# A change to a kernel

A Trainium2 kernel in raw Bass. Each change is traced through the code before it is run; then its result is given, and at the end why.

## The inputs

From the reference program:

~~~python
kernel_name = 'mk_sandwich_d1_jaxref_r8_4fcaf9'
~~~

The reference program's inputs, by name, type and shape:

~~~text
L0_attn_x: float32 [32, 256, 128]
L0_attn_in_proj_w: float32 [128, 512]
L0_attn_conv_w: float32 [256, 1, 3]
L0_attn_conv_b: float32 [256]
L0_attn_x_proj_w: float32 [256, 288]
L0_attn_dt_proj_w: float32 [256, 256]
L0_attn_dt_proj_b: float32 [256]
L0_attn_out_proj_w: float32 [256, 128]
L0_attn_A_log: float32 [256, 16]
L0_attn_D_param: float32 [256]
L0_ffn_gate_w: float32 [16, 128]
L0_ffn_Wg: float32 [16, 256, 128]
L0_ffn_Wu: float32 [16, 256, 128]
L0_ffn_Wd: float32 [16, 128, 256]
L0_ffn_Ws_g: float32 [256, 128]
L0_ffn_Ws_u: float32 [256, 128]
L0_ffn_Ws_d: float32 [128, 256]
~~~

## The kernel

This version passes the check below. Parts that the changes do not touch are left out, as marked.

~~~python
from contextlib import ExitStack
import numpy as np
import concourse.bass as bass
from concourse import mybir
F32 = mybir.dt.float32
BF16 = mybir.dt.bfloat16
ALU = mybir.AluOpType
ACT = mybir.ActivationFunctionType
AX = mybir.AxisListType
P = 128
EPS = 1e-5
LOG = "natural_log"
LOG_EXP = "natural_log_exp_and_others"
def build(nc, a, out):
    B, S, DM = a["x"].shape
    TOK = B * S
    TILES = TOK // P
# ... lines 18 to 21 left out
    PAIRS = B // 2
    N = 2 * S
    CH = N // P
# ... lines 25 to 30 left out
    with ExitStack() as top:
        def sb(name, shape, dt=F32, ctx=top):
            return ctx.enter_context(nc.sbuf_tensor(name, shape, dt))
        def sem(name, ctx=top):
            return ctx.enter_context(nc.semaphore(name))
        X = sb("X", [P, TILES, DM])
        ident = sb("ident", [P, P])
# ... lines 38 to 41 left out
        eps = sb("eps", [P, 1])
        xhT = sb("xhT", [P, B, S + 2])
        O = xhT[:, :, 0:S].rearrange("p b (c d) -> p b c d", d=DM)
        x_back = [sem(f"x_back{i}") for i in range(2)]
        mamba(nc, a, X, xhT, O, ident, stats, mv, lnv, rstd, eps, x_v, bc_rows, x_back,
              dict(B=B, S=S, DM=DM, TILES=TILES, DI=DI, H2=H2, NG=NG, NSP=NSP, PAIRS=PAIRS, N=N,
                   CH=CH, STEPS=STEPS, ITEMS=ITEMS, SPI=SPI))
        experts(nc, a, X, O, xhT, ident, eps, out_v, x_back, dict(B=B, S=S, DM=DM, TILES=TILES))
def mamba(nc, a, X, xhT, O, ident, stats, mv, lnv, rstd, eps, x_v, bc_rows, x_back, k):
    B, S, DM, TILES, DI, H2, NG = (k[n] for n in ("B", "S", "DM", "TILES", "DI", "H2", "NG"))
    NSP, PAIRS, N, CH, STEPS, ITEMS, SPI = (
# ... lines 53 to 55 left out
    SP1 = S + 2
    with ExitStack() as ctx:
        def sb(name, shape, dt=F32):
            return ctx.enter_context(nc.sbuf_tensor(name, shape, dt))
        def sem(name):
            return ctx.enter_context(nc.semaphore(name))
        w_z = sb("w_z", [P, DI])
        w_conv = sb("w_conv", [P, 3, DI])
        conv_b = sb("conv_b", [P, H2])
        w_delta = sb("w_delta", [P, 2, DI])
# ... lines 66 to 71 stand in the diff
        zeros = sb("zeros", [P, 2 * SPI, 1])
        skip_diag = sb("skip_diag", [P, H2, P])
        fold = sb("fold", [P, 64])
        uz = sb("uz", [P, 2, 4, N])
        dd = sb("dd", [P, 2, H2, N])
        delta, absx = dd[:, 0], dd[:, 1]
        relux = sb("relux", [P, H2, N])
        logx = sb("logx", [P, H2, N])
        dup = sb("dup", [P, 2, 2, H2, 2, N])
        bcf = sb("bcf", [32, N])
# ... lines 82 to 84 left out
        da = ctx.enter_context(nc.psum_tensor("da", [P, 3, SPI, N], F32))
        yp = ctx.enter_context(nc.psum_tensor("yp", [P, N], F32))
# ... lines 87 to 93 left out
        tp = da[:, 0:2].rearrange("p k s n -> p (k s) n")
        wp = da[:, 2]
        QT, QP = TILES // 4, PAIRS // 4
        small = [(w_u, "w_u"), (w_z[:], "w_z"), (conv_b[:], "conv_b"), (w_xdT, "w_xdT"), (w_dt, "w_dt"),
                 (w_bc[:], "w_bc"), (dt_b[:], "dt_b"), (w_out[:], "w_out"), (decay[:], "a_log"), (dskip[:], "dskip")]
        SMALL = 16 * len(small)
        x_in = [sem(f"x_in{i}") for i in range(4)]
        w_loaded = sem("w_loaded")
        conv_loaded = sem("conv_loaded")
        id_zero = sem("id_zero")
        id_ready = sem("id_ready")
        pads_ready = sem("pads_ready")
# ... lines 106 to 111 stand in the diff
        wd_ready = sem("wd_ready")
        stats_ready = sem("stats_ready")
        mv_ready = sem("mv_ready")
        ln_ready = sem("ln_ready")
        rstd_ready = sem("rstd_ready")
# ... lines 117 to 139 left out
        c_in = [[sem(f"c_in{i}{half}") for half in range(2)] for i in range(2)]
# ... lines 141 to 144 left out
        before = BEFORE.index
# ... lines 146 to 176 left out
        def soft(m):
# ... lines 178 to 183 left out
        def _(pe):
            def project(stage, m, par, no):
# ... lines 186 to 194 left out
                elif stage in (Z0, Z1):
                    h = stage - Z0
                    last = nc.tensor.matmul(mp[:].rearrange("p (b t) -> p b t", b=2),
                                            w_z[:, h * P:(h + 1) * P],
                                            xhT[:, bass.ds(2 * m, 2), 1:S + 1], start=True, stop=True)
                elif stage in (DELTA0, DELTA1):
# ... lines 201 to 203 left out
                        last = nc.tensor.matmul(mp[:], w_delta[:, c, h * P:(h + 1) * P], u[:, c, :],
                                                start=(c == 0), stop=(c == 1))
                elif stage == BC:
                    for c in range(2):
                        last = nc.tensor.matmul(mp[0:32, :], w_bc[:, c, :], u[:, c, :], start=(c == 0), stop=(c == 1))
# ... lines 209 to 214 stand in the diff
                        last = nc.tensor.matmul(mp[:, c * DM:(c + 1) * DM], uz[:, par, h, c * P:(c + 1) * P],
                                                w_out[:, h, :], start=(h == 0), stop=(h == 1))
                last.then_inc(mp_ready, 1)
            def sums(m, par, step):
                h, q = step // 4, step % 4
                if q == 0:
                    if not (is_at(m, 0) and h == 0):
                        pe.wait_ge(gate_done, 2 * m + h)
                    nc.tensor.matmul(yp[:], skip_diag[:, h, :], uz[:, 1 - par, 2 + h, :], start=True, stop=False,
# ... lines 224 to 240 left out
            def turn(q):
                for n in range(QP * q, QP * q + QP):
                    pe.wait_ge(xh_ready, CH * (n + 1))
                    if n >= 4:
                        pe.wait_ge(tp_free, n - 3)
                    for c in range(CH):
                        last = nc.tensor.transpose(tp[:, n % 4, c * P:(c + 1) * P], xh[:, n % 4, c, :], ident[:])
                    last.then_inc(tp_ready, 1)
# ... lines 249 to 275 left out
            def body(n, par, uses, first, last):
# ... lines 277 to 296 left out
        def _(act):
# ... lines 298 to 302 left out
            def decays(n, par, uses, first, last, i):
# ... lines 304 to 317 left out
                src = dup[:, par, 0, h, g, :].rearrange("p (b t) -> p b t", b=2)
                for s in range(SPI):
                    col = (2 * h + g) * NSP + s0 + s
                    ins = nc.scalar.activation(factors[:, s, :].rearrange("p (b t) -> p b t", b=2)[:, :, 1:S], src[:, :, 1:S],
                                               ACT.Exp, scale=decay[:, col:col + 1])
                ins.then_inc(da_ready, 1)
            def evacuate(stage, m, par, no):
# ... lines 325 to 356 left out
            def inverse(part, t0, t1):
                act.wait_ge(mv_ready, t1)
                nc.scalar.activation(lnv[:, t0:t1], mv[:, t0:t1, 1], ACT.Ln, bias=eps[:, 0:1]).then_inc(ln_ready, 1)
                act.wait_ge(ln_ready, part + 1)
                nc.scalar.activation(rstd[:, t0:t1], lnv[:, t0:t1], ACT.Exp, scale=-0.5).then_inc(rstd_ready, 1)
            def turned(q):
                for n in range(QP * q, QP * q + QP):
                    act.wait_ge(tp_ready, n + 1)
                    nc.scalar.activation(xhT[:, 2 * n:2 * n + 2, 1:S + 1], tp[:, n % 4, :].rearrange("p (b t) -> p b t", b=2),
                                         ACT.Copy).then_inc(tp_free, 1)
# ... lines 367 to 398 left out
            def body(n, par, uses, first, last):
# ... lines 400 to 437 left out
        def _(pool):
# ... lines 439 to 452 left out
            def body(n, par, uses, first, last):
# ... lines 454 to 474 left out
        def _(dve):
# ... lines 476 to 480 left out
            def lost(m):
                dve.wait_ge(sp_log, m + 1)
                nc.vector.scalar_tensor_tensor(soft(m), soft(m), -1.0, absx, ALU.add, ALU.subtract).then_inc(sp_lost, 1)
# ... lines 484 to 487 left out
            def gate(n, par, h):
# ... lines 489 to 491 left out
                nc.vector.tensor_tensor(uz[:, par, h, :], yp[:], uz[:, par, h, :], ALU.mult).then_inc(gate_done, 1)
            def statistics(t0, t1):
                for t in range(t0, t1):
                    nc.vector.bn_stats(stats[:, t, :], X[:, t, :]).then_inc(stats_ready, 1)
                for t in range(t0, t1):
                    dve.wait_ge(stats_ready, t + 1)
                    nc.vector.bn_aggr(mv[:, t, :], stats[:, t, :]).then_inc(mv_ready, 1)
            def norm(q):
                for n in range(QP * q, QP * q + QP):
                    if n >= 4:
                        dve.wait_ge(tp_ready, n - 3)
                    for c in range(CH):
                        t = CH * n + c
                        nc.vector.tensor_scalar(xh[:, n % 4, c, :], X[:, t, :], mv[:, t, 0:1], rstd[:, t:t + 1],
                                                ALU.subtract, ALU.mult).then_inc(xh_ready, 1)
            nc.vector.memset(eps[:], EPS).then_inc(eps_ready, 1)
            dve.wait_ge(x_in[0], 16)
# ... lines 509 to 514 stand in the diff
            dve.wait_ge(id_ready, 1)
            for h in range(H2):
                nc.vector.tensor_scalar(skip_diag[:, h, :], ident[:], dskip[:, h:h + 1], None, ALU.mult).then_inc(skip_ready, 1)
            nc.vector.tensor_scalar(neg_ident[:], ident[:], -1.0, None, ALU.mult).then_inc(skip_ready, 1)
            nc.vector.tensor_tensor(fold[:], ident[:, 0:64], ident[:, 64:P], ALU.add).then_inc(skip_ready, 1)
            dve.wait_ge(rstd_ready, 1)
            norm(0)
            dve.wait_ge(exp_ready, 1)
            nc.vector.tensor_scalar(decay[:], decay[:], -1.0, None, ALU.mult).then_inc(decay_ready, 1)
# ... lines 524 to 532 left out
            def body(n, par, uses, first, last):
                for i in range(ITEMS):
# ... lines 535 to 538 left out
                    nc.vector.tensor_tensor_scan(to.rearrange("p s t -> p (s t)"), factors.rearrange("p s t -> p (s t)"),
                                                 ring.rearrange("p s t -> p (s t)"),
                                                 0.0, ALU.mult, ALU.add).then_inc(scan_done, 1)
# ... lines 542 to 560 left out
        def _(sp):
            def spread(m, par, uses):
# ... lines 563 to 605 left out
            for i in range(2):
                half = slice(i * TILES // 2, (i + 1) * TILES // 2)
                sp.wait_ge(hc_dve, DVE_C * (PAIRS - 1 + i))
                sp.wait_ge(hc_pool, POOL_C * (PAIRS - 1 + i))
                sp.dma_start(X[:, half, :], x_v[:, half, :]).then_inc(x_back[i], 16)
def experts(nc, a, X, O, xhT, ident, eps, out_v, x_back, k):
    B, S, DM, TILES = (k[n] for n in ("B", "S", "DM", "TILES"))
    E, F = a["wgT"].shape[1:]
    CAP = int(S * 2.0 / E)
    FH = F // P
    PAIRS, N, CH = B // 2, 2 * S, 2 * S // P
    GB = P // E
    GROUPS = B // GB
    SLOTS = E * CAP
    EG = SLOTS // P
    Y = O
    with ExitStack() as ctx:
        def sb(name, shape, dt=F32, c=ctx):
            return c.enter_context(nc.sbuf_tensor(name, shape, dt))
        def ps(name, shape, c):
            return c.enter_context(nc.psum_tensor(name, shape, F32))
        def sems(c, *names):
            return [c.enter_context(nc.semaphore(n)) for n in names]
        mvf = sb("mvf", [P, TILES, 2])
        rstdf = sb("rstdf", [P, TILES])
        gate_wT = sb("gate_wT", [P, E])
        wsgT = sb("wsgT", [P, F])
        wsuT = sb("wsuT", [P, F])
        wsdT = sb("wsdT", [P, FH, DM])
        mask_e = sb("mask_e", [P, E])
        mask_b = sb("mask_b", [P, GB])
        pick_b = sb("pick_b", [P, GB, P], BF16)
        row_t = sb("row_t", [P, S])
        col_t = sb("col_t", [P, 2])
        idx_x = sb("idx_x", [P, GROUPS, SLOTS], BF16)
        slot_i = sb("slot_i", [P, EG, GROUPS, GB])
        slot_w = sb("slot_w", [P, EG, GROUPS, GB])
        def normed(dve, dst, t):
            return nc.vector.tensor_scalar(dst, X[:, bass.ds(t, 1), :], mvf[:, bass.ds(t, 1), 0], rstdf[:, bass.ds(t, 1)],
                                           ALU.subtract, ALU.mult)
        with ExitStack() as c:
# ... lines 647 to 663 stand in the diff
            scores = sb("scores", [P, 2, B, E], c=c)
            rest = sb("rest", [P, GROUPS, 2, S], c=c)
            L = sb("L", [P, TILES, E], c=c)
            best = sb("best", [P, GROUPS, CAP], c=c)
# ... lines 668 to 699 stand in the diff
                nc.gpsimd.iota(i_p[:], pattern=[[P, 2]], base=0, channel_multiplier=1).then_inc(iota_ready, 1)
                pool.wait_ge(ones_set, 2)
                nc.gpsimd.affine_select(out=mask_b[:], in_=mask_b[:], compare_op=ALU.is_ge, fill=0.0, base=0,
                                        pattern=[[-E, GB]], channel_multiplier=1).then_inc(masks_ready, 1)
                pool.wait_ge(masks_ready, 1)
                nc.gpsimd.affine_select(out=mask_b[:], in_=mask_b[:], compare_op=ALU.is_ge, fill=0.0, base=E - 1,
                                        pattern=[[E, GB]], channel_multiplier=-1).then_inc(masks_ready, 1)
                for n in range(GB):
                    if n:
# ... lines 709 to 865 stand in the diff
                nc.vector.reciprocal(den[:], den[:]).then_inc(soft, 1)
                dve.wait_ge(soft, 4)
                lv = L[:].rearrange("p (b c) e -> p c b e", c=2)
                dv = den[:].rearrange("p (b c) -> p c b", c=2)
# ... lines 870 to 897 stand in the diff
                dve.wait_ge(sl_out, 2)
# ... lines 899 to 973 stand in the diff
        w_in = sems(ctx, *(f"we{i}" for i in range(WB)))
        def load_weights(sp, n, par):
            for tile, name in zip(weights, ("wgT", "wuT", "wdT")):
                sp.dma_start(tile[:, par], a[name][:, bass.ds(n, 1)]).then_inc(w_in[par], 16)
        gather(nc, XG, normed, idx_x, pick_b, col_t, load_weights, k)
        XO = XG[:].rearrange("p (g e) b c -> p g (e b c)", g=EG).rearrange("p g (b d) -> p g b d", d=DM)
        first_out = sb("first_out", [P, 1, B, DM])
        run_experts(nc, XG, XO, first_out, weights, w_in, load_weights)
        scatter(nc, X, Y, [first_out[:, 0]] + [XO[:, g] for g in range(EG - 1)], row_t, slot_i, slot_w, eps, out_v, k)
def by_two(eng, count, body, tail=1):
# ... lines 984 to 989 left out
def is_at(n, *values):
    return isinstance(n, int) and n in values
def gather(nc, XG, normed, idx_x, pick_b, col_t, load_weights, k):
    E, B, CAP = XG.shape[1:]
    SLOTS, GB, DM = E * CAP, pick_b.shape[1], k["DM"]
    with ExitStack() as c:
        def sb(name, shape, dt=F32):
            return c.enter_context(nc.sbuf_tensor(name, shape, dt))
# ... lines 998 to 1002 left out
        xp = c.enter_context(nc.psum_tensor("xp", [P, 2, SLOTS], F32))
        ip_ready, ib_ready, hot_ready, xt_ready, hi_ready, rest_ready, mid_ready, low_ready, xp_ready, xp_free = [
            c.enter_context(nc.semaphore(n + "_g")) for n in (
# ... lines 1006 to 1009 left out
        def _(sp):
# ... lines 1011 to 1013 left out
        def _(pe):
# ... lines 1015 to 1019 left out
            def take(n, par):
# ... lines 1021 to 1024 left out
                for h in range(2):
                    parts = x_hi[:, bass.ds(n, 1), h, :], x_lo[:, par, 0, h, :], x_lo[:, par, 1, h, :]
                    for i, part in enumerate(parts):
                        mm = nc.tensor.matmul(xp[:, par], part, hot[:, par, h, :], start=(h + i == 0), stop=(h + i == 3))
# ... lines 1029 to 1045 left out
        def _(act):
# ... lines 1047 to 1059 left out
            def body(n, par):
                if not is_at(n, B - 2, B - 1):
                    index_copy(n + 2, par)
                    middle(n + 2, par)
                if not is_at(n, B - 4, B - 3, B - 2, B - 1):
                    high(n + 4)
                act.wait_ge(xp_ready, n + 1)
                nc.scalar.activation(XG[:, :, bass.ds(n, 1), :], xp[:, par].rearrange("p (e c) -> p e c", e=E), ACT.Copy
                                     ).then_inc(xp_free, 1)
# ... lines 1069 to 1077 left out
        def _(dve):
# ... lines 1079 to 1081 left out
            def body(n, par):
                dve.wait_ge(ib_ready, n + 1)
                if not is_at(n, 0, 1):
                    dve.wait_ge(xp_ready, n - 1)
                for h in range(2):
                    mark = nc.vector.tensor_scalar(hot[:, par, h, :], ib[:, par], col_t[:, h:h + 1], None, ALU.is_equal)
                mark.then_inc(hot_ready, 1)
                if not is_at(n, B - 4, B - 3, B - 2, B - 1):
                    norms(n + 4)
# ... lines 1091 to 1094 left out
        def _(pool):
            def rest(n):
# ... lines 1097 to 1102 left out
            def body(n, par):
                if not is_at(n, B - 2, B - 1):
                    low(n + 2, par)
                if not is_at(n, B - 4, B - 3, B - 2, B - 1):
                    rest(n + 4)
# ... lines 1108 to 1114 left out
def run_experts(nc, XG, XO, first_out, weights, w_in, load_weights):
    E, B, CAP = XG.shape[1:]
    wg, wu, wd = weights
    FH = wd.shape[2]
    CB = B // 2
    M = CB * CAP
    DM = wd.shape[3]
# ... lines 1122 to 1124 left out
        def sb(name, shape):
            return c.enter_context(nc.sbuf_tensor(name, shape, F32))
        gl, hx = sb("glx", [P, FH, M]), sb("hx", [P, 2, FH, M])
        gp = c.enter_context(nc.psum_tensor("gpx", [P, FH, M], F32))
        up = c.enter_context(nc.psum_tensor("upx", [P, FH, M], F32))
        dp = c.enter_context(nc.psum_tensor("dpx", [P, 2, M], F32))
        gp_ready, up_ready, gl_ready, hx_ready, dp_ready, dp_free = [
            c.enter_context(nc.semaphore(n)) for n in ("gpx_ready", "upx_ready", "glx_ready", "hx_ready", "dpx_ready", "dpx_free")]
# ... lines 1133 to 1150 left out
            def down(n, par, chunk):
                k = 2 * n + chunk
                pe.wait_ge(hx_ready, FH * k + FH)
                if not is_at(k, 0, 1):
                    pe.wait_ge(dp_free, k - 1)
                for q in range(M // P):
                    for h in range(FH):
                        mm = nc.tensor.matmul(dp[:, chunk, q * DM:(q + 1) * DM], hx[:, chunk, h, q * P:(q + 1) * P],
                                              wd[:, par, h, :], start=(h == 0), stop=(h == FH - 1))
                mm.then_inc(dp_ready, 1)
# ... lines 1161 to 1176 left out
            def gelus(k):
                for h in range(FH):
                    act.wait_ge(gp_ready, FH * k + h + 1)
                    if not is_at(k, 0):
                        act.wait_ge(hx_ready, FH * (k - 1) + h + 1)
                    nc.scalar.activation(gl[:, h], gp[:, h], ACT.Gelu).then_inc(gl_ready, 1)
# ... lines 1183 to 1205 left out
            def body(k, par):
                for h in range(FH):
                    dve.wait_ge(gl_ready, FH * k + h + 1)
                    dve.wait_ge(up_ready, FH * k + h + 1)
                    if not is_at(k, 0, 1):
                        dve.wait_ge(dp_ready, k - 1)
                    nc.vector.tensor_tensor(hx[:, par, h], gl[:, h], up[:, h], ALU.mult).then_inc(hx_ready, 1)
# ... lines 1213 to 1215 left out
    S, DM, TILES = k["S"], k["DM"], k["TILES"]
    B, EG = k["B"], len(made)
    G4, GB = 4, B // 4
# ... lines 1219 to 1224 left out
        def sb(name, shape):
            return c.enter_context(nc.sbuf_tensor(name, shape, F32))
# ... lines 1227 to 1229 left out
        st, part = sb("st5", [P, TILES, 6]), sb("part5", [P, 3, TILES])
        mean, lnv, rstd, shift = [sb(n, [P, TILES]) for n in ("mean5", "lnv5", "rstd5", "shift5")]
        yp = c.enter_context(nc.psum_tensor("yss", [P, 2, 512], F32))
# ... lines 1233 to 1314 left out
            def norm(g):
                for t in range(2 * GB * g, 2 * GB * (g + 1) - AT):
                    yt = Y[:, t // 2, t % 2, :]
                    nc.vector.tensor_scalar(yt, yt, mean[:, t:t + 1], rstd[:, t:t + 1], ALU.subtract, ALU.mult
                                            ).then_inc(n_dve, 1)
# ... lines 1320 to 1359 left out
    DI, E, F, D = i["attn_out_proj_w"].shape[0], *i["ffn_Wg"].shape
# ... lines 1361 to 1385 left out
~~~

## The check

Each version is built for the chip and then run in the instruction-level simulator with its race detector on. The run must end, and the outputs must be finite and agree with the reference within bounds. A version can fail by a data race, a semaphore race, a deadlock, NaN or inf, wrong values, a read of memory that it has not written, or a refusal by the build. The simulator fills memory that was never written with NaN and refuses most reads of bytes that still belong to an earlier tile.

## Change 1, to the kernel above

~~~diff
--- before.py
+++ after.py
@@ -66,6 +66,7 @@
         w_bc = sb("w_bc", [P, 2, 32])
         dt_b = sb("dt_b", [P, H2])
         w_out = sb("w_out", [P, 2, DM])
+        w_mean = sb("w_mean", [P, 2])
         decay = sb("decay", [P, NG * NSP])
         dskip = sb("dskip", [P, H2])
         neg_ident = sb("neg_ident", [P, P])
@@ -106,6 +107,7 @@
         eps_ready = sem("eps_ready")
         exp_ready = sem("exp_ready")
         decay_ready = sem("decay_ready")
+        centred = sem("centred")
         wc_ready = sem("wc_ready")
         skip_ready = sem("skip_ready")
         wp_ready = sem("wp_ready")
@@ -209,6 +211,8 @@
                 last.then_inc(mp_ready, 1)
             def output(m, par, no):
                 pe.wait_ge(mp_free, no)
+                if is_at(m, 0):
+                    pe.wait_ge(centred, 4)
                 pe.wait_ge(gate_done, 2 * m + 2)
                 for c in range(CH):
                     for h in range(H2):
@@ -509,6 +513,12 @@
             statistics(0, QT)
             dve.wait_ge(w_loaded, SMALL)
             nc.vector.tensor_scalar(decay[:], decay[:], 60.0, None, ALU.min).then_inc(decay_ready, 1)
+            nc.vector.tensor_reduce(w_mean[:], w_out[:], AX.X, ALU.add).then_inc(centred, 1)
+            dve.wait_ge(centred, 1)
+            nc.vector.tensor_scalar(w_mean[:], w_mean[:], 1.0 / DM, None, ALU.mult).then_inc(centred, 1)
+            dve.wait_ge(centred, 2)
+            for c in range(2):
+                nc.vector.tensor_scalar(w_out[:, c, :], w_out[:, c, :], w_mean[:, c:c + 1], None, ALU.subtract).then_inc(centred, 1)
             dve.wait_ge(conv_loaded, 16)
             nc.vector.tensor_tensor(w_conv[:], conv_rows, w_u.unsqueeze(1).broadcast_to([P, 3, DI]), ALU.mult
                                     ).then_inc(wc_ready, 1)
@@ -647,17 +657,16 @@
             G4 = 4
             GP, GT = PAIRS // G4, TILES // G4
             st = sb("st", [P, TILES, 6], c=c)
-            mvo = sb("mvo", [P, TILES, 2], c=c)
+            var_o = sb("var_o", [P, TILES], c=c)
             part = sb("part", [P, 2, TILES], c=c)
             lno = sb("lno", [P, 2, TILES], c=c)
             rstdo = sb("rstdo", [P, TILES], c=c)
             i_t = sb("i_t", [P, S], mybir.dt.int32, c=c)
             i_p = sb("i_p", [P, 2], mybir.dt.int32, c=c)
             xf = sb("xf", [P, 2, CH, DM], c=c)
-            hT = sb("hT", [P, GP, N], c=c)
             gl = sb("gl", [P, FH, N], c=c)
             hs = sb("hs", [P, FH, N], c=c)
-            tp, lp, yp = ps("tp3", [P, N], c), ps("lp3", [P, N], c), ps("yp3", [P, N], c)
+            tp, lp, yp = ps("tp3", [P, 2, N], c), ps("lp3", [P, N], c), ps("yp3", [P, N], c)
             gp, up = ps("gp", [P, FH, N], c), ps("up", [P, FH, N], c)
             top = sb("top", [P, TILES], c=c)
             den = sb("den", [P, TILES], c=c)
@@ -668,32 +677,41 @@
             best_i = sb("best_i", [P, GROUPS, CAP], mybir.dt.uint32, c=c)
             best_f = sb("best_f", [P, GROUPS, CAP], c=c)
             w_x = sb("w_x", [P, GROUPS, SLOTS], c=c)
-            sp_t = [v[:, S * i:S * (i + 1)] for v in (tp, lp) for i in range(2)]
-            sl = ps("sl", [P, GROUPS, 2, EG, GB], c)
+            sp_t = [tp[:, g // 2, S * (g % 2):S * (g % 2) + S] for g in range(GROUPS)]
+            sl = lp[:, 0:GROUPS * 2 * EG * GB].rearrange("p (g w e b) -> p g w e b", g=GROUPS, w=2, e=EG)
             me = mask_e[:].unsqueeze(2).broadcast_to([P, E, CAP])
             soft, exp_done, sc_ready, turned_s, found, taken, spread, expanded, w_expanded, sl_ready, sl_out = sems(
                 c, "soft", "exp_done", "sc_ready", "turned_s", "found", "taken", "spread", "expanded", "w_expanded",
                 "sl_ready", "sl_out")
             wf_loaded, ones_set, masks_ready, iota_ready, copied = sems(
                 c, "wf_loaded", "ones_set", "masks_ready", "iota_ready", "copied")
-            so_ready, mo_ready, lo_ready, ro_ready, on_ready = sems(c, "so_ready", "mo_ready", "lo_ready", "ro_ready", "on_ready")
+            so_ready, mo_ready, lo_ready, ro_ready, on_ready, x0_ready = sems(
+                c, "so_ready", "mo_ready", "lo_ready", "ro_ready", "on_ready", "x0_ready")
             sx_ready, mx_ready, lx_ready, rx_ready, x_ready = sems(c, "sx_ready", "mx_ready", "lx_ready", "rx_ready", "x_ready")
             comb_ready, xf_ready, tp_ready, hT_ready, lp_ready, lp_free = sems(
                 c, "comb_ready", "xf_ready", "tp3_ready", "hT_ready", "lp_ready", "lp_free")
             gp_ready, gl_ready, up_ready, hs_ready, yp_ready, yp_free = sems(
                 c, "gp_ready", "gl_ready", "up_ready", "hs_ready", "yp_ready", "yp_free")
             block = c.enter_context(nc.Block())
-            def groups(eng, body):
-                body(0)
-                with eng.Fori(0, G4 - 2) as j:
-                    body(j + 1)
-            LAST = range(PAIRS - GP, PAIRS)
+            EARLY = (PAIRS - 1) // 3
+            def hT(n):
+                return xhT[:, 2 * n:2 * n + 2, 0:S]
             @block.sync
             def _(sp):
                 for tile, name in ((gate_wT, "gate_wT"), (wsgT, "wsgT"), (wsuT, "wsuT"), (wsdT, "wsdT")):
                     sp.dma_start(tile[:], a[name]).then_inc(wf_loaded, 16)
             @block.gpsimd
             def _(pool):
+                def residual(g):
+                    pool.wait_ge(ro_ready, g + 1)
+                    pool.wait_ge(x_back[2 * g // G4], 16)
+                    for n in range(GP * g, GP * g + GP):
+                        for t in range(CH * n, CH * n + CH):
+                            o = O[:, t // 2, t % 2, :]
+                            nc.gpsimd.tensor_scalar(o, o, rstdo[:, t:t + 1], None, ALU.mult).then_inc(on_ready, 1)
+                        pool.wait_ge(on_ready, CH * (n - GP) + CH)
+                        gx = X[:, CH * n:CH * n + CH, :].rearrange("p (b c) d -> p b c d", c=2)
+                        nc.gpsimd.tensor_tensor(gx, gx, O[:, 2 * n:2 * n + 2], ALU.add).then_inc(x_ready, 1)
                 nc.gpsimd.memset(mask_e[:], 0.0).then_inc(ones_set, 1)
                 nc.gpsimd.memset(mask_b[:], 1.0).then_inc(ones_set, 1)
                 nc.gpsimd.iota(i_t[:], pattern=[[1, S]], base=0, channel_multiplier=0).then_inc(iota_ready, 1)
@@ -709,157 +727,159 @@
                         pool.wait_ge(masks_ready, n + 2)
                     nc.gpsimd.affine_select(out=mask_e[:], in_=mask_e[:], compare_op=ALU.not_equal, fill=1.0,
                                             base=-E * n, pattern=[[-1, E]], channel_multiplier=1).then_inc(masks_ready, 1)
-                for half in range(2):
-                    pool.wait_ge(x_back[half], 16)
-                    with pool.Fori(half * PAIRS // 2, (half + 1) * PAIRS // 2) as n:
-                        pool.wait_ge(on_ready, CH * n + CH)
-                        gx = X[:, bass.ds(CH * n, CH), :].rearrange("p (b c) d -> p b c d", c=2)
-                        nc.gpsimd.tensor_tensor(gx, gx, O[:, bass.ds(2 * n, 2)], ALU.add).then_inc(x_ready, 1)
+                for g in range(1, G4):
+                    residual(g)
                 for g in range(GROUPS):
                     pool.wait_ge(found, GROUPS * (CAP // 8 - 1) + g + 1)
                     nc.gpsimd.tensor_tensor(w_x[:, g].rearrange("p (e c) -> p e c", e=E), me,
                                             best[:, g].unsqueeze(1).broadcast_to([P, E, CAP]), ALU.mult).then_inc(w_expanded, 1)
             @block.scalar
             def _(act):
-                def inverse(g, mvt, r, l, ready, l_ready, r_ready):
-                    nc.scalar.preload_act_table_set(LOG_EXP)
-                    act.wait_ge(ready, 2 * g + 2)
-                    nc.scalar.activation(lno[:, l, bass.ds(g * GT, GT)], mvt[:, bass.ds(g * GT, GT), 1], ACT.Ln,
-                                         scale=1.0 / P, bias=eps[:, 0:1]).then_inc(l_ready, 1)
+                def inverse(g, var, r, l, l_ready, r_ready):
+                    gs = slice(g * GT, (g + 1) * GT)
+                    nc.scalar.activation(lno[:, l, gs], var[:, gs], ACT.Ln, scale=1.0 / P, bias=eps[:, 0:1]).then_inc(l_ready, 1)
                     act.wait_ge(l_ready, g + 1)
-                    nc.scalar.activation(r[:, bass.ds(g * GT, GT)], lno[:, l, bass.ds(g * GT, GT)], ACT.Exp,
-                                         scale=-0.5).then_inc(r_ready, 1)
+                    nc.scalar.activation(r[:, gs], lno[:, l, gs], ACT.Exp, scale=-0.5).then_inc(r_ready, 1)
                 def inverse_o(g):
-                    inverse(g, mvo, rstdo, 0, mo_ready, lo_ready, ro_ready)
+                    act.wait_ge(mo_ready, g + 1)
+                    inverse(g, var_o[:], rstdo, 0, lo_ready, ro_ready)
                 def inverse_x(g):
-                    inverse(g, mvf, rstdf, 1, mx_ready, lx_ready, rx_ready)
-                def turned(n, i):
+                    act.wait_ge(mx_ready, 2 * g + 2)
+                    inverse(g, mvf[:, :, 1], rstdf, 1, lx_ready, rx_ready)
+                def turned(n):
                     act.wait_ge(tp_ready, n + 1)
-                    if not is_at(n, 0, 1, 2, 3):
-                        act.wait_ge(up_ready, FH * (n - 3))
-                    nc.scalar.activation(hT[:, i, :], tp[:], ACT.Copy).then_inc(hT_ready, 1)
-                def gelus(n):
-                    for h in range(FH):
-                        act.wait_ge(gp_ready, FH * n + h + 1)
-                        if not is_at(n, 0):
-                            act.wait_ge(hs_ready, FH * (n - 1) + h + 1)
-                        nc.scalar.activation(gl[:, h], gp[:, h], ACT.Gelu).then_inc(gl_ready, 1)
-                def evacuate(n):
-                    act.wait_ge(yp_ready, n + 1)
-                    nc.scalar.activation(Y[:, bass.ds(2 * n, 2)], yp[:].rearrange("p (b c d) -> p b c d", b=2, d=DM),
+                    nc.scalar.activation(hT(n), tp[:, n % 2].rearrange("p (b t) -> p b t", b=2), ACT.Copy).then_inc(hT_ready, 1)
+                def gelu(m, h):
+                    act.wait_ge(gp_ready, FH * m + h + 1)
+                    if m:
+                        act.wait_ge(hs_ready, FH * (m - 1) + h + 1)
+                    nc.scalar.activation(gl[:, h], gp[:, h], ACT.Gelu).then_inc(gl_ready, 1)
+                def evacuate(m):
+                    act.wait_ge(yp_ready, m + 1)
+                    nc.scalar.activation(Y[:, 2 * m:2 * m + 2], yp[:].rearrange("p (b c d) -> p b c d", b=2, d=DM),
                                          ACT.Copy).then_inc(yp_free, 1)
-                def body(g):
-                    for i in range(GP):
-                        n = GP * g + i
-                        gelus(n)
-                        if i == 1:
-                            inverse_o(g + 1)
-                        if i < 3:
-                            turned(n + 1, i + 1)
-                            evacuate(n)
-                        else:
-                            inverse_x(g + 1)
-                            evacuate(n)
-                            turned(n + 1, 0)
+                nc.scalar.preload_act_table_set(LOG_EXP)
                 inverse_o(0)
                 inverse_x(0)
-                turned(0, 0)
-                groups(act, body)
-                for i in range(1, GP):
-                    turned(LAST[i], i)
-                gelus(LAST[0])
-                act.wait_ge(soft, 2)
-                nc.scalar.activation(L[:], L[:], ACT.Exp).then_inc(exp_done, 1)
-                for n in LAST[1:]:
-                    gelus(n)
-                    evacuate(n - 1)
-                evacuate(LAST[-1])
+                inverse_o(1)
+                for n in range(PAIRS):
+                    g = n // GP
+                    turned(n)
+                    if n % GP == 1 and g < G4 - 1:
+                        nc.scalar.preload_act_table_set(LOG_EXP)
+                        inverse_x(g + 1)
+                        if g < G4 - 2:
+                            inverse_o(g + 2)
+                    if n % 3 == 2:
+                        for h in range(FH):
+                            gelu(n // 3, h)
+                    if n > 3 and n % 3 == 1:
+                        evacuate(n // 3 - 1)
+                evacuate(EARLY - 1)
+                for m in range(EARLY, PAIRS):
+                    gelu(m, 0)
+                    if m > EARLY:
+                        evacuate(m - 1)
+                    gelu(m, 1)
+                    if m == EARLY:
+                        act.wait_ge(soft, 2)
+                        nc.scalar.activation(L[:], L[:], ACT.Exp).then_inc(exp_done, 1)
+                evacuate(PAIRS - 1)
                 act.wait_ge(yp_free, PAIRS)
             @block.vector
             def _(dve):
-                def statistics(g, which, source, s_ready, mvt, m_ready):
+                combined = iter(range(1, 100))
+                def deviations(g, source, s_ready):
+                    gs = slice(g * GT, (g + 1) * GT)
                     for t in range(GT * g, GT * g + GT):
                         nc.vector.bn_stats(st[:, t, :], source(t)).then_inc(s_ready, 1)
                     dve.wait_ge(s_ready, GT * g + GT)
-                    gs = bass.ds(g * GT, GT)
-                    s_ap, d_ap = part[:, 0, gs], part[:, 1, gs]
-                    nc.vector.tensor_tensor(s_ap, st[:, gs, 1], st[:, gs, 4], ALU.add).then_inc(comb_ready, 1)
+                    return gs, part[:, 0, gs], part[:, 1, gs]
+                def statistics_o(g):
+                    gs, _, d_ap = deviations(g, lambda t: O[:, t // 2, t % 2, :], so_ready)
+                    nc.vector.tensor_tensor(var_o[:, gs], st[:, gs, 2], st[:, gs, 5], ALU.add)
                     nc.vector.tensor_tensor(d_ap, st[:, gs, 1], st[:, gs, 4], ALU.subtract).then_inc(comb_ready, 1)
-                    nc.vector.tensor_tensor(mvt[:, gs, 1], st[:, gs, 2], st[:, gs, 5], ALU.add).then_inc(comb_ready, 1)
-                    dve.wait_ge(comb_ready, 8 * g + 4 * which + 3)
-                    nc.vector.tensor_scalar(mvt[:, gs, 0], s_ap, 0.5, None, ALU.mult).then_inc(m_ready, 1)
+                    dve.wait_ge(comb_ready, next(combined))
                     nc.vector.scalar_tensor_tensor(d_ap, d_ap, P / 4, d_ap, ALU.mult, ALU.mult).then_inc(comb_ready, 1)
-                    dve.wait_ge(comb_ready, 8 * g + 4 * which + 4)
-                    nc.vector.tensor_tensor(mvt[:, gs, 1], mvt[:, gs, 1], d_ap, ALU.add).then_inc(m_ready, 1)
-                def statistics_o(g):
-                    statistics(g, 0, lambda t: O[:, t // 2, t % 2, :], so_ready, mvo, mo_ready)
+                    dve.wait_ge(comb_ready, next(combined))
+                    nc.vector.tensor_tensor(var_o[:, gs], var_o[:, gs], d_ap, ALU.add).then_inc(mo_ready, 1)
                 def statistics_x(g):
-                    dve.wait_ge(x_ready, GP * (g + 1))
-                    statistics(g, 1, lambda t: X[:, t, :], sx_ready, mvf, mx_ready)
-                def norm_o(g):
-                    dve.wait_ge(ro_ready, g + 1)
-                    for t in range(GT * g, GT * g + GT):
-                        o = O[:, t // 2, t % 2, :]
-                        nc.vector.tensor_scalar(o, o, mvo[:, t, 0:1], rstdo[:, t:t + 1], ALU.subtract, ALU.mult
-                                                ).then_inc(on_ready, 1)
-                def norm(n, par):
-                    if not is_at(n, 0, 1):
+                    if g:
+                        dve.wait_ge(x_ready, GP * g)
+                    else:
+                        dve.wait_ge(x0_ready, GT)
+                    gs, s_ap, d_ap = deviations(g, lambda t: X[:, t, :], sx_ready)
+                    nc.vector.tensor_tensor(s_ap, st[:, gs, 1], st[:, gs, 4], ALU.add)
+                    nc.vector.tensor_tensor(mvf[:, gs, 1], st[:, gs, 2], st[:, gs, 5], ALU.add)
+                    nc.vector.tensor_tensor(d_ap, st[:, gs, 1], st[:, gs, 4], ALU.subtract).then_inc(comb_ready, 1)
+                    dve.wait_ge(comb_ready, next(combined))
+                    nc.vector.tensor_scalar(mvf[:, gs, 0], s_ap, 0.5, None, ALU.mult).then_inc(mx_ready, 1)
+                    nc.vector.scalar_tensor_tensor(d_ap, d_ap, P / 4, d_ap, ALU.mult, ALU.mult).then_inc(comb_ready, 1)
+                    dve.wait_ge(comb_ready, next(combined))
+                    nc.vector.tensor_tensor(mvf[:, gs, 1], mvf[:, gs, 1], d_ap, ALU.add).then_inc(mx_ready, 1)
+                def norm(n):
+                    dve.wait_ge(rx_ready, n // GP + 1)
+                    if n > 1:
                         dve.wait_ge(tp_ready, n - 1)
                     for i in range(CH):
-                        ins = normed(dve, xf[:, par, i, :], CH * n + i)
+                        ins = normed(dve, xf[:, n % 2, i, :], CH * n + i)
                     ins.then_inc(xf_ready, 1)
                 def take_logits(n):
                     dve.wait_ge(lp_ready, n + 1)
-                    nc.vector.tensor_copy(L[:, bass.ds(CH * n, CH), :], lp[:, 0:CH * E].rearrange("p (c e) -> p c e", e=E)
+                    nc.vector.tensor_copy(L[:, CH * n:CH * n + CH, :], lp[:, 0:CH * E].rearrange("p (c e) -> p c e", e=E)
                                           ).then_inc(lp_free, 1)
-                def products(n):
-                    if not is_at(n, 0):
-                        dve.wait_ge(yp_ready, n)
+                def products(m):
+                    if m:
+                        dve.wait_ge(yp_ready, m)
                     for h in range(FH):
-                        dve.wait_ge(up_ready, FH * n + h + 1)
-                        dve.wait_ge(gl_ready, FH * n + h + 1)
+                        dve.wait_ge(up_ready, FH * m + h + 1)
+                        dve.wait_ge(gl_ready, FH * m + h + 1)
                         nc.vector.tensor_tensor(hs[:, h], gl[:, h], up[:, h], ALU.mult).then_inc(hs_ready, 1)
-                def body(g):
-                    for i in range(GP):
-                        n, par = GP * g + i, i % 2
-                        take_logits(n)
-                        products(n)
-                        if i < 2:
-                            norm(n + 2, par)
-                        if i == 0:
-                            statistics_o(g + 1)
-                        elif i == 1:
-                            norm_o(g + 1)
-                        elif i == 2:
-                            statistics_x(g + 1)
-                        else:
-                            dve.wait_ge(rx_ready, g + 2)
-                            norm(n + 1, 1 - par)
-                            norm(n + 2, par)
+                def round_of(r, g):
+                    src = sp_t[g] if r == 0 else rest[:, g, (r - 1) % 2, :]
+                    if r == 0:
+                        dve.wait_ge(turned_s, g + 1)
+                    else:
+                        dve.wait_ge(taken, GROUPS * (r - 1) + g + 1)
+                    b8 = best[:, g, 8 * r:8 * r + 8]
+                    nc.vector.max(b8, src).then_inc(found, 1)
+                    dve.wait_ge(found, GROUPS * r + g + 1)
+                    nc.vector.max_index(best_i[:, g, 8 * r:8 * r + 8], b8, src).then_inc(spread, 1)
+                    if r < CAP // 8 - 1:
+                        nc.vector.match_replace(rest[:, g, r % 2, :], b8, src, -1.0).then_inc(taken, 1)
                 statistics_o(0)
                 dve.wait_ge(iota_ready, 2)
                 nc.vector.tensor_copy(row_t[:], i_t[:]).then_inc(copied, 1)
                 nc.vector.tensor_copy(col_t[:], i_p[:]).then_inc(copied, 1)
-                norm_o(0)
-                dve.wait_ge(masks_ready, 2 + GB)
-                nc.vector.tensor_copy(pick_b[:], mask_b[:].unsqueeze(2).broadcast_to([P, GB, P])).then_inc(copied, 1)
+                dve.wait_ge(ro_ready, 1)
+                dve.wait_ge(x_back[0], 16)
+                for t in range(GT):
+                    nc.vector.scalar_tensor_tensor(X[:, t, :], O[:, t // 2, t % 2, :], rstdo[:, t:t + 1], X[:, t, :],
+                                                   ALU.mult, ALU.add).then_inc(x0_ready, 1)
                 statistics_x(0)
-                dve.wait_ge(rx_ready, 1)
-                norm(0, 0)
-                norm(1, 1)
-                for g in range(G4 - 1):
-                    body(g)
-                norm(LAST[2], 0)
-                take_logits(LAST[0])
-                norm(LAST[3], 1)
-                for n in LAST[1:]:
-                    take_logits(n)
+                statistics_o(1)
+                for n in range(PAIRS):
+                    g = n // GP
+                    norm(n)
+                    if n:
+                        take_logits(n - 1)
+                    if n > 3 and n % 3 == 1:
+                        products(n // 3 - 1)
+                    if n % GP == 1 and g < G4 - 1:
+                        statistics_x(g + 1)
+                    if n in (0, 2):
+                        statistics_o(2 + n // 2)
+                    if n == 3:
+                        dve.wait_ge(masks_ready, 2 + GB)
+                        nc.vector.tensor_copy(pick_b[:], mask_b[:].unsqueeze(2).broadcast_to([P, GB, P])).then_inc(copied, 1)
+                products(EARLY - 1)
+                take_logits(PAIRS - 1)
                 dve.wait_ge(lp_free, PAIRS)
                 wide = [P, TILES, E]
                 nc.vector.tensor_reduce(top[:], L[:], AX.X, ALU.max).then_inc(soft, 1)
                 dve.wait_ge(soft, 1)
                 nc.vector.tensor_tensor(L[:], L[:], top[:].unsqueeze(2).broadcast_to(wide), ALU.subtract).then_inc(soft, 1)
-                products(LAST[0])
+                products(EARLY)
                 dve.wait_ge(exp_done, 1)
                 nc.vector.tensor_reduce(den[:], L[:], AX.X, ALU.add).then_inc(soft, 1)
                 dve.wait_ge(soft, 3)
@@ -870,28 +890,21 @@
                 for h in range(2):
                     nc.vector.tensor_tensor(scores[:, h], lv[:, h], dv[:, h].unsqueeze(2).broadcast_to([P, B, E]),
                                             ALU.mult).then_inc(sc_ready, 1)
-                for r in range(CAP // 8):
-                    if r < GP - 1:
-                        products(LAST[r + 1])
+                rounds = CAP // 8
+                for r in range(rounds):
+                    products(EARLY + 1 + r)
                     for g in range(GROUPS):
-                        src = sp_t[g] if r == 0 else rest[:, g, (r - 1) % 2, :]
-                        if r == 0:
-                            dve.wait_ge(turned_s, g - g % 2 + 2)
-                        else:
-                            dve.wait_ge(taken, GROUPS * (r - 1) + g + 1)
-                        b8 = best[:, g, 8 * r:8 * r + 8]
-                        nc.vector.max(b8, src).then_inc(found, 1)
-                        dve.wait_ge(found, GROUPS * r + g + 1)
-                        nc.vector.max_index(best_i[:, g, 8 * r:8 * r + 8], b8, src).then_inc(spread, 1)
-                        if r < CAP // 8 - 1:
-                            nc.vector.match_replace(rest[:, g, r % 2, :], b8, src, -1.0).then_inc(taken, 1)
-                n = CAP // 8 * GROUPS
+                        round_of(r, g)
+                products(EARLY + 1 + rounds)
+                n = rounds * GROUPS
                 dve.wait_ge(spread, n)
                 nc.vector.tensor_copy(best_f[:], best_i[:]).then_inc(spread, 1)
                 dve.wait_ge(spread, n + 1)
                 for g in range(GROUPS):
                     nc.vector.tensor_tensor(idx_x[:, g].rearrange("p (e c) -> p e c", e=E), me,
                                             best_f[:, g].unsqueeze(1).broadcast_to([P, E, CAP]), ALU.mult).then_inc(expanded, 1)
+                for m in range(EARLY + 2 + rounds, PAIRS):
+                    products(m)
                 dve.wait_ge(sl_ready, 1)
                 nc.vector.tensor_copy(slot_i[:], sl[:, :, 0].rearrange("p g e b -> p e g b")).then_inc(sl_out, 1)
                 nc.vector.tensor_copy(slot_w[:], sl[:, :, 1].rearrange("p g e b -> p e g b")).then_inc(sl_out, 1)
@@ -899,75 +912,72 @@
                 dve.wait_ge(copied, 3)
             @block.tensor
             def _(pe):
-                def turn(n, par):
+                def turn(n):
                     pe.wait_ge(xf_ready, n + 1)
-                    if not is_at(n, 0):
-                        pe.wait_ge(hT_ready, n)
+                    if n > 1:
+                        pe.wait_ge(hT_ready, n - 1)
                     for i in range(CH):
-                        mm = nc.tensor.transpose(tp[:, i * P:(i + 1) * P], xf[:, par, i, :], ident[:])
+                        mm = nc.tensor.transpose(tp[:, n % 2, i * P:(i + 1) * P], xf[:, n % 2, i, :], ident[:])
                     mm.then_inc(tp_ready, 1)
-                def logits(n, k):
+                def logits(n):
                     pe.wait_ge(hT_ready, n + 1)
-                    if not is_at(n, 0):
+                    if n:
                         pe.wait_ge(lp_free, n)
                     for i in range(CH):
-                        mm = nc.tensor.matmul(lp[:, i * E:(i + 1) * E], hT[:, k, i * P:(i + 1) * P], gate_wT[:],
+                        mm = nc.tensor.matmul(lp[:, i * E:(i + 1) * E], hT(n)[:, i // 2, i % 2 * P:(i % 2 + 1) * P], gate_wT[:],
                                               start=True, stop=True)
                     mm.then_inc(lp_ready, 1)
-                def gate_up(n, k):
-                    for h in range(FH):
-                        if not is_at(n, 0):
-                            pe.wait_ge(gl_ready, FH * (n - 1) + h + 1)
-                            pe.wait_ge(hs_ready, FH * (n - 1) + h + 1)
-                        nc.tensor.matmul(gp[:, h], wsgT[:, h * P:(h + 1) * P], hT[:, k, :], start=True, stop=True
-                                         ).then_inc(gp_ready, 1)
-                        nc.tensor.matmul(up[:, h], wsuT[:, h * P:(h + 1) * P], hT[:, k, :], start=True, stop=True
-                                         ).then_inc(up_ready, 1)
-                def down(n):
-                    pe.wait_ge(hs_ready, FH * n + FH)
-                    if not is_at(n, 0):
-                        pe.wait_ge(yp_free, n)
+                def gate_up(m, h):
+                    if m:
+                        pe.wait_ge(gl_ready, FH * (m - 1) + h + 1)
+                        pe.wait_ge(hs_ready, FH * (m - 1) + h + 1)
+                    gv, uv = (v[:, h].rearrange("p (b t) -> p b t", b=2) for v in (gp, up))
+                    nc.tensor.matmul(gv, wsgT[:, h * P:(h + 1) * P], hT(m), start=True, stop=True).then_inc(gp_ready, 1)
+                    nc.tensor.matmul(uv, wsuT[:, h * P:(h + 1) * P], hT(m), start=True, stop=True).then_inc(up_ready, 1)
+                def down(m):
+                    pe.wait_ge(hs_ready, FH * m + FH)
+                    if m:
+                        pe.wait_ge(yp_free, m)
                     for i in range(CH):
                         for h in range(FH):
                             mm = nc.tensor.matmul(yp[:, i * DM:(i + 1) * DM], hs[:, h, i * P:(i + 1) * P], wsdT[:, h, :],
                                                   start=(h == 0), stop=(h == FH - 1))
                     mm.then_inc(yp_ready, 1)
-                def body(g):
-                    for k in range(GP):
-                        n, par = GP * g + k, k % 2
-                        logits(n, k)
-                        gate_up(n, k)
-                        if k < 3:
-                            turn(n + 1, 1 - par)
-                        down(n)
-                        if k == 3:
-                            turn(n + 1, 1 - par)
+                def turn_scores():
+                    pe.wait_ge(sc_ready, 2)
+                    for g in range(GROUPS):
+                        for h in range(2):
+                            mm = nc.tensor.transpose(sp_t[g][:, h * P:(h + 1) * P],
+                                                     scores[:, h, g * GB:(g + 1) * GB, :].rearrange("p b e -> p (b e)"), ident[:])
+                        mm.then_inc(turned_s, 1)
+                def slots():
+                    for g in range(GROUPS):
+                        for w, (x, mask, ready) in enumerate(((idx_x, pick_b[:, :, 0], expanded), (w_x, mask_b[:], w_expanded))):
+                            pe.wait_ge(ready, g + 1)
+                            for e in range(EG):
+                                mm = nc.tensor.matmul(sl[:, g, w, e, :], x[:, g, e * P:(e + 1) * P], mask, start=True, stop=True)
+                    mm.then_inc(sl_ready, 1)
                 pe.wait_ge(wf_loaded, 64)
-                turn(0, 0)
-                groups(pe, body)
-                logits(LAST[0], 0)
-                for k in range(1, GP):
-                    turn(LAST[k], k % 2)
-                    logits(LAST[k], k)
-                gate_up(LAST[0], 0)
-                down(LAST[0])
-                gate_up(LAST[1], 1)
-                pe.wait_ge(sc_ready, 2)
-                for g in range(GROUPS):
-                    for h in range(2):
-                        mm = nc.tensor.transpose(sp_t[g][:, h * P:(h + 1) * P],
-                                                 scores[:, h, g * GB:(g + 1) * GB, :].rearrange("p b e -> p (b e)"), ident[:])
-                    mm.then_inc(turned_s, 1)
-                down(LAST[1])
-                for k in range(2, GP):
-                    gate_up(LAST[k], k)
-                    down(LAST[k])
-                for g in range(GROUPS):
-                    for w, (x, mask, ready) in enumerate(((idx_x, pick_b[:, :, 0], expanded), (w_x, mask_b[:], w_expanded))):
-                        pe.wait_ge(ready, g + 1)
-                        for e in range(EG):
-                            mm = nc.tensor.matmul(sl[:, g, w, e, :], x[:, g, e * P:(e + 1) * P], mask, start=True, stop=True)
-                mm.then_inc(sl_ready, 1)
+                turn(0)
+                for n in range(PAIRS):
+                    if n + 1 < PAIRS:
+                        turn(n + 1)
+                    logits(n)
+                    if n % 3 == 2:
+                        for h in range(FH):
+                            gate_up(n // 3, h)
+                    if n and n % 3 == 0:
+                        down(n // 3 - 1)
+                for m in range(EARLY, PAIRS):
+                    gate_up(m, 0)
+                    if m > EARLY:
+                        down(m - 1)
+                    gate_up(m, 1)
+                    if m == EARLY + 1:
+                        turn_scores()
+                    if m == PAIRS - 2:
+                        slots()
+                down(PAIRS - 1)
         XG = sb("XG", [P, E, B, CAP])
         WB = 2
         weights = [sb("wg", [P, WB, F]), sb("wu", [P, WB, F]), sb("wd", [P, WB, FH, DM])]
~~~

### Trace

1. Hunks in order.
- `w_mean` [P,2] in SBUF and semaphore `centred` are added in mamba.
- `output` gains a wait `centred, 4` for m = 0.
- DVE centres `w_out` over DM before use.
- experts drops `mvo` and `hT`, adds `var_o`; `tp` grows to [P,2,N]; `sp_t` now lies wholly in `tp`; `sl` becomes a view of `lp`.
- `hT(n)` becomes a view of `xhT`, the bytes of O and Y. `x0_ready` is added.
- Pool scales and adds residual groups 1 to 3; DVE does group 0.
- ACT, DVE and PE loops are unrolled over PAIRS, with expert work every third pair; `round_of` has a new `turned_s` wait.

2. Sizes implied by the code: `body` used i up to 3, so GP = 4 and PAIRS = 16, B = 32. N = 2S is one bank of 512 fp32, so S = 256, CH = 4, TILES = 64, GT = 16. The old `sp_t` list held four views, so GROUPS = 4. That makes GB = 8, E = 16, CAP = 32, SLOTS = 512, EG = 4, with FH = 2 and EARLY = 5. PSUM: tp 2, lp 1, yp 1, gp 2, up 2, eight banks. `sl` needs 4·2·4·8 = 256 fp32, which fits `lp`. SBUF in experts shrinks by the 8 KiB of `hT`.

3. Centring. DVE waits `w_loaded, SMALL`, so `w_out` is loaded. Reduce makes `centred` 1, the scale 2, the two subtracts 4, each with the wait on what it reads. Rows with zero mean over DM give outputs with zero mean, so dropping the mean from the O norm is sound algebra. Is PE ordered at its first read? `is_at(m, 0)` holds only for an integer m; the call sites of `output` are left out. Even otherwise, `gate_done` 2 comes from DVE instructions queued after the centring, on a strict FIFO engine.

4. Statistics. `combined` yields 1, 2, 3 and so on; each statistics call increments `comb_ready` twice and takes two values, so the waits match in program order. `var_o` is written without an increment, but a later DVE instruction in the FIFO carries one and is waited on. `mo_ready` is 1 per group, matched by `g + 1`; `mx_ready` is 2 per group, matched by `2 * g + 2`. Reuse of `part` and `st` between o(g) and x(g): x(0) follows `ro_ready` 1, and x(g) follows `x_ready`, which follows `ro_ready` g+1. Those are closed.

5. Residuals. Pool at g = 1: `x_back[2 // 4]` is half 0, pairs 4 to 7, correct; g = 2 and 3 take half 1. `on_ready` for n = 4 is 4, which is four increments; for n = 15 it is 48, also right. `statistics_x(1)` waits `x_ready` 4. Group 0: `O * rstdo + X`, both inputs starting on partition 0, then `x0_ready` 16. All match.

6. Does `hT(n)` overwrite O too early? `turned(n)` waits `tp_ready`, which follows norm(n), which follows `rx_ready`, which follows statistics of X, which follows the residual add that read O. Does `evacuate(m)` overwrite hT(m) too early? It waits `yp_ready` m+1 from down(m), which PE issues after logits(m) and both gate_up(m), and matmuls complete in order. Neither overlap is possible.

7. Deadlock, first trips. PE at n = 3: turn(4) needs norm(4), which needs `rx_ready` 2 from ACT at n = 1, fed by DVE statistics_x(1) at n = 1, fed by Pool and inverse_o(1), issued before the loop. down(0) needs products(0), at DVE n = 4 after take_logits(3), whose logits(3) stands before down(0). ACT evacuate(0) at n = 4 follows turned(4), whose turn(4) is also before down(0).
Middle, n = 5: DVE does norm(5), take_logits(4), statistics_x(2); `x_ready` 8 needs `ro_ready` 3, from ACT n = 1, fed by statistics_o(2) at DVE n = 0. PE turn(6) needs norm(6), with no cycle.
Last, n = 15: down(4) needs products(4), issued right after the DVE loop; its gelu(4) came at n = 14.

8. Tail. PE m = 6: gate_up(6,0), down(5), gate_up(6,1), then `turn_scores`. `sc_ready` 2 needs products(5) and `exp_done`; ACT gives that after gelu(5,1). DVE then does products(6), whose `up_ready` 14 stands before `turn_scores` in PE's queue. `slots()` at m = 14 needs `expanded`, issued by DVE after products(10); products(11) to (15) precede the `sl_ready` wait. No cycle.

9. Two-slot PSUM. turn(n) waits `hT_ready` n−1, the evacuation of n−2 from the same bank; PE writes bank (n+1)%2 while ACT reads bank n%2. gp and up are one bank per h, with waits on both readers. `turn_scores` overwrites tp after `hT_ready` 16, waited in logits(15). `slots` overwrites lp after take_logits(15), through `expanded`. Clean.

10. Within `turn_scores`, which banks do writer and reader touch? `sp_t[g]` is `tp[:, g // 2, S * (g % 2):...]`: g = 0 and 1 share tp bank 0, g = 2 and 3 share bank 1. PE does two transposes for g = 0, increments `turned_s` to 1, then writes g = 1 into the same bank with no wait between. DVE in round 0 runs `dve.wait_ge(turned_s, g + 1)`, so for g = 0 it goes at 1 and `nc.vector.max(b8, src)` reads bank 0 on all 128 partitions. The removed line waited `g - g % 2 + 2`, that is 2 for both halves of bank 0.

11. Does something else order them? Between `sc_ready` 2 and round 0, DVE runs products(6), whose waits are `yp_ready` 6, `up_ready` 13 and 14, `gl_ready` 13 and 14. All of those come from PE instructions in front of `turn_scores`, or from ACT. Nothing makes DVE see the g = 1 transposes complete. The same holds for g = 2 against g = 3 in bank 1. Products(6) may delay DVE, but that is timing, not order. The Trainium skill's PSUM page says a TensorE write and a VectorE access in one bank and quadrant collide even on disjoint columns, and asks for semaphore guarding by bank.

12. Weighing. The other semaphore counts, view reuse and queue orders traced above hold. The one unguarded access is round 0's read of `sp_t[0]` at `turned_s` 1, while PE may still be writing `sp_t[1]` in the same bank. It has no ordering edge, so the race detector is expected to report a PSUM bank conflict. The remaining doubt is whether it judges by order or by the actual times.

Verdict before the run: it fails with a data race (chance of passing: 14 in 100).

### Result

The version failed with a data race.

~~~text
PsumBankConflict: PSUM bank conflict (core 0): DVE READ(tp3) and the earlier PE WRITE(tp3) both use PSUM bank 0, partitions 0-31, and nothing orders them: the earlier instruction is PE instruction #1236 and engine DVE is only synchronized with PE instructions through #1234.
Prior Instruction I-4227 :  PE Matmult out=[dt.float32@tp3_set+384:[[1024, 128], [1, 128]]] in=[dt.float32@ident_set:[[128, 128], [1, 128]], dt.float32@scores_set+640:[[1024, 128], [1, 128]]] start_tensor_calc=True stop_tensor_calc=True is_transpose=True tile_size=(128, 128) tile_position=(0, 0)  update:S[turned_s]++1
Current Instruction I-3770 : DVE Max wait:S[turned_s]>=1 out=[dt.float32@best_set:[[128, 128], [1, 8]]] in=[dt.float32@tp3_set:[[1024, 128], [1, 256]]]  update:S[found]++1
~~~

## Trying a fix

Step 10 found it. DVE `Max` reads tp3 bank 0 for g = 0 at `turned_s` 1, through PE #1234; PE #1236, writing at +384, is the second transpose of g = 1. The wait must cover both groups of a bank.

~~~diff
--- before.py
+++ after.py
@@ -839,5 +839,5 @@
                     src = sp_t[g] if r == 0 else rest[:, g, (r - 1) % 2, :]
                     if r == 0:
-                        dve.wait_ge(turned_s, g + 1)
+                        dve.wait_ge(turned_s, g - g % 2 + 2)
                     else:
                         dve.wait_ge(taken, GROUPS * (r - 1) + g + 1)
~~~

For g = 0 and 1 DVE now waits for `turned_s` 2, for g = 2 and 3 for 4, so each bank of `tp` is finished before its first read. Bank 1 may still be written while bank 0 is read, which is allowed. `turn_scores` issues all four increments with no wait on DVE in between, so no deadlock arises and the count of 4 is reached. What remains is a later fault that the early stop hid, in `slots` or the tail. Chance of passing: 88 in 100.

The patched version passed the check.

The pass confirms that the altered `turned_s` wait removes the reported conflict and that no second fault shows in the simulator; the patched version was not run on a chip. It cures the fault. It gives up the overlap of the round 0 search of g = 0 with the transposes of g = 1, and likewise of g = 2 with g = 3. The rest of the change stays.

## Why change 1 failed

The deciding rule is in the Trainium skill's PSUM page: guard PSUM by bank and quadrant, not by address. Before the change the wait was `g - g % 2 + 2`, which let DVE into a shared bank only once both of its groups were written. On a chip (not run) an overlap raises `PSUM_COLLISION` and corrupts reads, by that page.

The trace in hindsight. The forecast before the run of the change was right, with the right cause. Step 10 decided it by setting `g + 1` beside two groups per bank and the removed `g - g % 2 + 2`; step 11 showed that the waits of products(6) come from work before `turn_scores`.

Step 12 was too narrow in calling the read of `sp_t[0]` by round 0 "the one unguarded access": step 11 had already named g = 2 against g = 3, and `max_index` and `match_replace` of round 0 read the same `src` behind the same wait. The one patched line covers all of these.

The message's row of 1024 = 2·512 confirms N = 512, and the `best` row of 128 = 4·32 fits GROUPS and CAP. The doubt in step 12 is settled: the check reports that "nothing orders them". Step 3 noted that the call sites of `output` are left out, and gave the order through `gate_done` 2 as an argument that does not need them.

To carry over. When a change alters a semaphore count guarding a PSUM read, list which accesses by other engines touch the same bank and quadrants, and check that each is ordered before the read or after it, not only the writes to the columns read. Here the writes of the bank's other group had no order after the read, so the count had to cover them.
